# A change to a kernel

A Trainium2 kernel in raw Bass. Each change is traced through the code before it is run; then its result is given, and at the end why.

## The inputs

From the reference program:

~~~python
kernel_name = 'mk_lm_tower_d1_tok_ids512_r4_483175'
~~~

The reference program's inputs, by name, type and shape:

~~~text
x: int32 [2, 1024]
L0_tok_emb_table: float32 [125, 128]
L0_tok_conv_w: float32 [128, 4, 2]
L0_attn_Wq: float32 [512, 128]
L0_attn_Wk: float32 [512, 128]
L0_attn_Wv: float32 [512, 128]
L0_attn_Wo: float32 [128, 512]
L0_ffn_ln_g: float32 [128]
L0_ffn_ln_b: float32 [128]
L0_ffn_attn_w: float32 [128, 128]
L0_ffn_attn_b: float32 [128]
L0_ffn_gate_w: float32 [8, 128]
L0_ffn_fc1_w: float32 [8, 512, 128]
L0_ffn_fc1_b: float32 [8, 512]
L0_ffn_fc2_w: float32 [8, 128, 512]
L0_ffn_fc2_b: float32 [8, 128]
L0_ffn_next_w: float32 [128, 128]
L0_ffn_next_b: float32 [128]
~~~

## The kernel

This version passes the check below. Parts that the changes do not touch are left out, as marked.

~~~python
from contextlib import ExitStack
import concourse.bass as bass
from concourse import mybir
F32 = mybir.dt.float32
F32R = mybir.dt.float32r
I32 = mybir.dt.int32
ALU = mybir.AluOpType
ACT = mybir.ActivationFunctionType
AX = mybir.AxisListType
C = 128
B, S = 2, 1024
HEADS, D = 8, 64
PAIRS = HEADS // 2
STEPS = B * PAIRS
CHUNK = 128
NCH = B * S // CHUNK
KCH = S // CHUNK
GROUP = 4
NG = NCH // GROUP
E, HID = 8, 512
HC = HID // 128
DUOS = B * E // 2
TAPS = 2
EPS = 1e-5
SCALE = float(D) ** -0.5
BANK = 512
SLOTS = 3
UNITS = 2 * KCH
PARTS = KCH
TILES = KCH
CONV_BANK = (0, 1, 6, 7)
MAXES = [(v, qc, keys) for v in range(STEPS) for qc in range(KCH) for keys in range(2)]
AHEAD = 12
ROW_COUNT = 16 * 2 * GROUP
WARM_START = 24
VOCAB_ROWS = 128
EARLY_EXPERTS, LATE_EXPERTS = range(4), range(4, E)
LATE_FEATURES = ("features",)
PROLOGUE = ([("k", 0), ("q", 0)] + [("max", *m) for m in MAXES[:6]] + [LATE_FEATURES]
            + [("max", *m) for m in MAXES[6:AHEAD]])
VALUES_BEHIND = {("q", 0): (0, 1), ("max", *MAXES[2]): (2, 3, 4, 5), ("max", *MAXES[5]): (6, 7),
                 ("max", *MAXES[7]): (8, 9, 10, 11), ("max", *MAXES[10]): (12, 13, 14, 15)}
EXP_TABLE_BEHIND = ("max", *MAXES[6])
FFN_ITEMS = {(STEPS - 1, 0): [("wo",)], (STEPS - 1, 3): [("nt",)], (STEPS - 1, 5): [("xa",)], (STEPS - 1, 6): [("last den", 0)]}
PREFILLED = (2, 4, 6)
UNFILLED = ((0, 2, 0), (STEPS - 1, 4, 0), (STEPS - 1, 4, 1))
def units_of(s, part):
    return [(s, 2 * (part % 4) + i, part // 4) for i in range(2)]
def beside_values(s, part):
    items = []
    if part == 0 and s + 1 < STEPS:
        items += [("k", s + 1), ("q", s + 1)]
    if part == 3 and s > 0:
        items.append(("den", s - 1))
    return items + FFN_ITEMS.get((s, part), [])
def part_items(s, part):
    maxes = [("max", *m) for m in MAXES[AHEAD + 2 * (s * PARTS + part):][:2]]
    items = maxes[:1]
    items += [("exp", *u) for u in units_of(s, part)] + maxes[1:]
    beside = beside_values(s, part)
    items += beside
    if part % 4 < 3:
        items.append(("fill", *units_of(s, part + 1)[0]))
    if s > 0 or part > 0:
        items += [("pv", *u) for u in units_of(*divmod(s * PARTS + part - 1, PARTS))]
    if part == 0 and s > 0:
        items.append(("o", s - 1, 1))
    if part == 4:
        items += [("o", s, 0)] * (s + 1 < STEPS) + [("inv", s - 1)] * (s > 0)
    if s == STEPS - 1 and part in (1, 2, 3):
        items.append(("norms", part))
    return items
def step_items(s):
    items = [item for part in range(PARTS) for item in part_items(s, part)]
    if s == STEPS - 1:
        items += [("join",)] + [("pv", *u) for u in units_of(s, PARTS - 1)] + [("hidden",), ("last den", 1)]
    return items
NO_SLOT = ("join", "hidden", "pv", "o", "inv", "norms", "fill")
def numbered(items, first):
    n = first
    for item in items:
        if item[0] in NO_SLOT:
            yield item, None
        else:
            yield item, n
            n += 1
STEP_ITEMS = [step_items(s) for s in range(STEPS)]
FIRST = [len(PROLOGUE)]
for items_of_step in STEP_ITEMS:
    FIRST.append(FIRST[-1] + len([i for i in items_of_step if i[0] not in NO_SLOT]))
ALL_ITEMS = PROLOGUE + [i for items_of_step in STEP_ITEMS for i in items_of_step if i[0] not in NO_SLOT]
FIRST_SLOT, LATE_SLOT, SUMS_SLOT = ((FIRST[-1] - 3 + i) % SLOTS for i in range(3))
def unit(s, kc, half):
    return s * UNITS + half * KCH + kc
WHOLE_SLOT = ("exp", "max", "k", "q")
FILLED = [item[1:] for n, item in enumerate(ALL_ITEMS)
          if item[0] == "exp" and item[2] in PREFILLED and item[1:] not in UNFILLED and ALL_ITEMS[n - SLOTS][0] in WHOLE_SLOT]
def filled_up_to(turn):
    return len([u for u in FILLED if 2 * u[0] + u[2] <= turn])
def tile_added(s, kc):
    return s // 2 * (KCH - 1) + (kc - 1 if kc > 1 else kc + 1)
def sums_made(s, half):
    return s // 2 * (KCH - 1) + (KCH - 3 if (s, half) == (STEPS - 1, 1) else KCH - 1)
def build(nc, x, tables, w_in, wo_in, small_in, next_b, fc_in, out):
    VOCAB = VOCAB_ROWS
    with ExitStack() as ctx:
        def sem(name):
            return ctx.enter_context(nc.semaphore(name))
        def sb(name, shape, dt=F32, scope=ctx):
            return scope.enter_context(nc.sbuf_tensor(name, shape, dt))
        slots = [ctx.enter_context(nc.psum_tensor(f"slot{i}", [128, 2 * BANK], F32)) for i in range(SLOTS)]
        acc_o = ctx.enter_context(nc.psum_tensor("acc_o", [128, 2 * BANK], F32))
        def bank(k):
            t = slots[k // 2] if k < 2 * SLOTS else acc_o
            return t[:, (k % 2) * BANK:(k % 2 + 1) * BANK]
# ... lines 116 to 130 left out
        residual = sb("residual", [128, NCH, C])
        attn_out = sb("attn_out", [128, STEPS, S])
        v_all = sb("v_all", [128, STEPS, KCH, 2 * D])
# ... lines 134 to 138 left out
        with ExitStack() as att:
# ... lines 140 to 143 left out
            inv_flat = sb("inv_flat", [128, 2 * S // 128], F32, att)
            inv_sb = sb("inv_sb", [128, S], F32, att)
            def operands(p, scope):
                return [sb(f"{name}{p}", [128, S], F32R, scope) for name in ("q_round", "q_rest", "k_round", "k_rest", "max_rows_of")]
            probs = [sb(f"probs{i}", [128, 2, BANK], F32, att) for i in range(TILES)]
            half_maxes = sb("half_maxes", [128, 2, KCH, 2], F32, att)
            maxes = sb("maxes", [128, 2, KCH], F32R, att)
            max_planes = [sb(f"max_plane{i}", [128, 2 * BANK], F32, att) for i in range(2)]
            minus_rows = sb("minus_rows", [128, CHUNK], F32R, att)
            odd_operands = operands(1, att)
            with ExitStack() as early:
                xR = sb("xR", [C, B * S], F32R, early)
                xL = sb("xL", [C, B * S], F32R, early)
                q_round, q_rest, k_round, k_rest, max_rows_of = zip(operands(0, early), odd_operands)
                wR = sb("wR", [C, 2, PAIRS, 2 * D], F32R, early)
                wL = sb("wL", [C, 2, PAIRS, 2 * D], F32R, early)
            fc_late = sb("fc_late", [128, E - len(EARLY_EXPERTS), 2, HC, C], F32, att)
# ... lines 161 to 173 left out
        PAD = 2 * NCH * C
# ... lines 175 to 180 left out
        def expert(e):
            return fc_early[:, e] if e in EARLY_EXPERTS else fc_late[:, e - LATE_EXPERTS[0]]
# ... lines 183 to 195 left out
        v_filled, v_sb = sem("v_filled"), sem("v_sb")
# ... lines 197 to 201 left out
        exped = sem("exped")
        rounded = sem("rounded")
        split = sem("split")
        maxed = sem("maxed")
        max_joined = sem("max_joined")
        rows_loaded = sem("rows_loaded")
        rows_stored, plane_loaded, filled_in = sem("rows_stored"), sem("plane_loaded"), sem("filled_in")
        summed = [[sem(f"summed_{p}_{half}") for half in ("low", "high")] for p in ("even", "odd")]
        den_copied = sem("den_copied")
        o_copied = sem("o_copied")
# ... lines 212 to 217 left out
        h1_made = sem("h1_made")
# ... lines 219 to 224 left out
        wo_filled, nt_filled, xa_filled = sem("wo_filled"), sem("nt_filled"), sem("xa_filled")
# ... lines 226 to 228 left out
        def release(item):
            kind = item[0]
            if kind == "exp":
                return exped, unit(*item[1:]) + 1
            if kind in "qk":
                return split, 2 * item[1] + (1 if kind == "k" else 2)
            if kind == "max":
                return maxed, MAXES.index(item[1:]) + 1
            if kind == "features":
                return x_rest, NG
            if kind == "wo":
                return h1_made, 2
            if kind == "nt":
                return normT_made, 1
            if kind == "xa":
                return xa_made, 2
            return (inverted, STEPS + item[1]) if kind == "last den" else (den_copied, item[1] + 1)
        def head_rows(h):
            return slice(h * D, (h + 1) * D)
        last_pair = sums[STEPS % 2][0]
        duo_slots, late_slot = (slots[FIRST_SLOT], slots[SUMS_SLOT]), slots[LATE_SLOT]
        rows_dram = nc.dram_tensor("rows_scratch", [2, 2, BANK], F32, kind="Internal").ap()
        inv_dram = nc.dram_tensor("inv_scratch", [128, 2 * S // 128], F32, kind="Internal").ap()
        out_d = out.rearrange("b (j e p) c -> b j p e c", e=2, p=CHUNK)
        block = ctx.enter_context(nc.Block())
        @block.sync
        def _(sp):
# ... lines 256 to 274 left out
            def max_rows(v, half):
# ... lines 276 to 284 left out
                    for h in range(2):
                        sp.dma_start(max_rows_of[v % 2][h * D:h * D + 1, qc * CHUNK:(qc + 1) * CHUNK].bitcast(F32),
                                     maxes[:, h, qc:qc + 1].bitcast(F32)).then_inc(rows_loaded, 16)
                sp.wait_ge(rows_loaded, ROW_COUNT * (i + 1))
                if i > 1:
                    sp.wait_ge(plane_loaded, 16 * (i - 1))
                sp.dma_start(rows_dram[half], max_rows_of[v % 2][0:128:D, half * BANK:(half + 1) * BANK].bitcast(F32)).then_inc(rows_stored, 16)
                sp.wait_ge(rows_stored, 16 * i + 16)
                if i > 1:
                    sp.wait_ge(filled_in, filled_up_to(i - 2))
                sp.dma_start(max_planes[half][:, :], rows_dram[half:half + 1].rearrange("a h n -> a (h n)").partition_broadcast(128)
                             .rearrange("p a n -> p (a n)")).then_inc(plane_loaded, 16)
            def load_experts(which, loaded):
                for e in which:
                    sp.dma_start(expert(e), fc_in[e]).then_inc(loaded, 16)
# ... lines 300 to 302 left out
            for s in range(STEPS):
# ... lines 304 to 310 left out
                if s in (PAIRS, PAIRS + 1):
                    load_experts(early[s % PAIRS * 2:][:2], fc_loaded[0])
                elif s == STEPS - 2:
                    sp.wait_ge(split, 2 * STEPS)
                    load_experts(late[:2], fc_loaded[1])
            load_experts(late[2:], fc_loaded[1])
            for d in range(DUOS):
# ... lines 318 to 325 left out
        def _(pe):
# ... lines 327 to 345 left out
            def x_to_features(g, to):
                for j in range(GROUP):
                    last = pe.transpose(to[:, j * CHUNK:(j + 1) * CHUNK], x1[:, g * GROUP + j, :], ident[:, :])
                return last
# ... lines 350 to 364 left out
            def prep_item(item, slot):
                kind = item[0]
                if kind != "features":
                    v = item[1]
                    p = v % 2
                if kind in "qk":
                    w = "qk".index(kind)
                    for half in range(2):
                        if v == 0 and kind == "k":
                            pe.wait_ge(x_rest, half + 1)
                        cols = slice(v // PAIRS * S + half * BANK, v // PAIRS * S + (half + 1) * BANK)
                        for i, (ws, xs) in enumerate(((wR, xR), (wL, xR), (wR, xL))):
                            last = pe.matmul(slot[:, half * BANK:(half + 1) * BANK], ws[:, w, v % PAIRS, :], xs[:, cols],
                                             start=(i == 0), stop=(i == 2))
                elif kind == "features":
                    pe.wait_ge(x_late_normed, 1)
                    for g in range(NG // B, NG):
                        last = x_to_features(g, slot[:, g % (NG // B) * BANK:(g % (NG // B) + 1) * BANK])
                else:
                    _, _, qc, half = item
                    if qc == 0 and half == 0:
                        pe.wait_ge(rounded, 2 * v + 2)
                    for h in range(2):
                        last = pe.matmul(slot[:, h * BANK:(h + 1) * BANK],
                                         q_round[p][head_rows(h), qc * CHUNK:(qc + 1) * CHUNK],
                                         k_round[p][head_rows(h), half * BANK:(half + 1) * BANK], start=True, stop=True)
                last.then_inc(filled, 1)
            def wo_half(b, half, slot):
                for j in range(half * GROUP, (half + 1) * GROUP):
                    for r in range(PAIRS):
                        last = pe.matmul(slot[:, j * C:(j + 1) * C], attn_out[:, b * PAIRS + r, j * CHUNK:(j + 1) * CHUNK],
                                         woT[:, r, :], start=(r == 0), stop=(r == PAIRS - 1))
                return last
            def norm_transposed(b, slot):
                pe.wait_ge(n2_made, KCH * (b + 1))
                for j in range(KCH):
                    last = pe.transpose(slot[:, j * CHUNK:(j + 1) * CHUNK], normed2[:, j, :], ident[:, :])
                return last
# ... lines 403 to 412 left out
            def ffn_item(item, slot):
                kind = item[0]
                if kind == "wo":
                    pe.wait_ge(normalised, PAIRS)
                    pe.wait_ge(wo_loaded, 16)
                    wo_half(0, 0, slot)
                    last = wo_half(0, 1, slot)
                elif kind == "nt":
                    last = norm_transposed(0, slot)
                else:
# ... lines 423 to 425 left out
                last.then_inc(filled, 1)
            def scores(item, slot):
                _, s, kc, half = item
                p, keys, cols = s % 2, slice(kc * CHUNK, (kc + 1) * CHUNK), slice(half * BANK, (half + 1) * BANK)
                if kc == 0 and half == 0:
                    pe.wait_ge(split, 2 * s + 2)
                terms = [(k_round[p], q_round[p]), (k_round[p], q_rest[p]), (k_rest[p], q_round[p])]
                ahead = item[1:] in FILLED
                if not ahead:
                    terms.append((minus_rows, max_rows_of[p]))
                for i, (ks, qs) in enumerate(terms):
                    if i == 3 and kc == 0:
                        pe.wait_ge(rows_loaded, ROW_COUNT * (2 * s + half + 1))
                    for h in range(2):
                        stationary = ks[head_rows(h), :] if i == 3 else ks[head_rows(h), keys]
                        last = pe.matmul(slot[:, h * BANK:(h + 1) * BANK], stationary, qs[head_rows(h), cols],
                                         start=(i == 0 and not ahead), stop=(i == len(terms) - 1), skip_group_check=ahead)
                last.then_inc(filled, 1)
            def weigh_values(item):
                _, s, kc, half = item
                cols = slice(half * BANK, (half + 1) * BANK)
                pe.wait_ge(exped, unit(s, kc, half) + 1)
                if kc == 0 and s > 0:
                    pe.wait_ge(o_copied, 2 * s - 1 + half)
                for h in range(2):
                    last = pe.matmul(acc_o[head_rows(h), cols], v_all[:, s, kc, head_rows(h)],
                                     probs[unit(s, kc, half) % TILES][:, h, :], start=(kc == 0), stop=(kc == KCH - 1))
                last.then_inc(pv_done, 1)
            def denominators(s, slot):
                for half in range(2):
                    pe.wait_ge(summed[s % 2][half], sums_made(s, half))
                for half in range(2):
                    for h in range(2):
                        quad = 32 * (2 * h + half)
                        last = pe.matmul(slot[quad:quad + 32, 0:BANK], ones[:, 0:32], sums[s % 2][half][:, h, :], start=True, stop=True)
                last.then_inc(filled, 1)
# ... lines 462 to 473 left out
            def hidden(d):
                if d == 0:
                    for loaded, experts in zip(fc_loaded, (EARLY_EXPERTS, LATE_EXPERTS)):
                        pe.wait_ge(loaded, 16 * len(experts))
                    pe.wait_ge(*release(ALL_ITEMS[-3]))
                    pe.wait_ge(xa_made, 2)
                elif d == 1:
                    pe.wait_ge(inverted, STEPS + 1)
# ... lines 482 to 519 left out
            for s in range(STEPS):
                for item, n in numbered(STEP_ITEMS[s], FIRST[s]):
# ... lines 522 to 524 left out
                        hidden(0)
                    if n is None:
                        continue
                    slot = slots[n % SLOTS]
                    if item[0] == "exp" and item[1:] in FILLED:
                        pe.wait_ge(filled_in, FILLED.index(item[1:]) + 1)
                    else:
                        pe.wait_ge(*release(ALL_ITEMS[n - SLOTS]))
                    if item[0] == "exp":
                        scores(item, slot)
                    elif item[0] == "den":
# ... lines 536 to 541 left out
                        prep_item(item, slot)
            def late_wo(half):
                pe.wait_ge(last_normalised, half + 1)
                wo_half(1, half, late_slot).then_inc(wo_filled, 1)
            pe.wait_ge(*release(ALL_ITEMS[-2]))
            pe.wait_ge(normalised, STEPS - 1)
            late_wo(0)
            second(0)
# ... lines 550 to 568 left out
        def _(act):
# ... lines 570 to 578 left out
            def x_round(g, source):
                act.copy(xR[:, g * BANK:(g + 1) * BANK], source).then_inc(x_rounded, 1)
# ... lines 581 to 595 left out
                act.wait_ge(xt_filled, g + 1)
                x_round(g, bank(CONV_BANK[g]))
            def act_item(item, n):
                kind, slot = item[0], slots[n % SLOTS]
                if kind == "exp":
                    _, s, kc, half = item
                    u = unit(s, kc, half)
                    act.wait_ge(filled, n + 1)
                    if u >= TILES:
                        act.wait_ge(pv_done, u - TILES + 1)
                        before = (u - TILES) // UNITS
                        act.wait_ge(summed[before % 2][1 - half], tile_added(before, kc))
                    act.activation(probs[u % TILES][:, :, :].rearrange("p h n -> p (h n)"), slot[:, :],
                                   ACT.Exp, scale=SCALE).then_inc(exped, 1)
                elif kind == "features":
                    act.wait_ge(filled, n + 1)
                    for g in range(NG // B, NG):
                        x_round(g, slot[:, g % (NG // B) * BANK:(g % (NG // B) + 1) * BANK])
                elif kind in "qk":
                    act.wait_ge(filled, n + 1)
                    act.copy((q_round if kind == "q" else k_round)[item[1] % 2][:, :], slot[:, :]).then_inc(rounded, 1)
                elif kind == "den":
                    act.wait_ge(filled, n + 1)
                    if item[1] > 0:
                        act.wait_ge(den_spread, 16 * item[1])
                    act.copy(den_sb[:, :], slot[:, 0:BANK]).then_inc(den_copied, 1)
                elif kind == "nt":
                    act.wait_ge(filled, n + 1)
                    norm_t(0, slot)
                elif kind == "xa":
                    act.wait_ge(filled, n + 1)
                    for half in range(2):
                        xa_copy(0, half, slot)
            def ln_sqrt(b):
                act.wait_ge(ln_aggr, KCH * (b + 1))
                act.activation(std[:, 0, :], mv[:, :, 1], ACT.Sqrt, bias=eps[:, 0:1]).then_inc(ln_std, 1)
                act.activation(std[:, 1, :], mv[:, :, 1], ACT.Sqrt, scale=1.0 + EPS,
                               bias=eps_squared[:, 0:1]).then_inc(ln_std, 1)
# ... lines 634 to 644 left out
            def value_copy(t):
                b, kc = divmod(t, KCH)
                act.wait_ge(v_filled, t + 1)
                act.copy(v_all[:, b * PAIRS:(b + 1) * PAIRS, kc, :],
                         bank(6 + t % 2).rearrange("p (r d) -> p r d", r=PAIRS)).then_inc(v_sb, 1)
            def fill(unit_item):
                _, s, kc, half = unit_item
                n = ALL_ITEMS.index(("exp", s, kc, half))
                act.wait_ge(*release(ALL_ITEMS[n - SLOTS]))
                act.wait_ge(plane_loaded, 16 * (2 * s + half) + 16)
                act.activation(slots[n % SLOTS][:, :], max_planes[half][:, :], ACT.Copy, scale=-1.0).then_inc(filled_in, 1)
            def o_copy(s, half):
                cols = slice(half * BANK, (half + 1) * BANK)
                if s == 0 and half == 0:
                    act.wait_ge(residual_made, NG)
                act.wait_ge(pv_done, unit(s, KCH - 1, half) + 1)
                act.copy(attn_out[:, s, cols], acc_o[:, cols]).then_inc(o_copied, 1)
            for n, item in enumerate(PROLOGUE):
                act_item(item, n)
                if n == 1:
# ... lines 665 to 669 left out
                    value_copy(t)
            for s in range(STEPS):
                for item, n in numbered(STEP_ITEMS[s], FIRST[s]):
                    if item[0] == "fill" and item[1:] in FILLED:
                        fill(item)
                    elif item[0] == "o":
                        o_copy(item[1], item[2])
                    elif item == ("norms", 1):
                        ln_sqrt(0)
# ... lines 679 to 700 left out
            def late_norm_t():
                act.wait_ge(nt_filled, 1)
                norm_t(1, late_slot)
# ... lines 704 to 723 left out
        def _(dve):
# ... lines 725 to 753 left out
            def x_rests(g, source):
                dve.wait_ge(x_rounded, g + 1)
                dve.tensor_tensor(xL[:, g * BANK:(g + 1) * BANK], source,
                                  xR[:, g * BANK:(g + 1) * BANK].bitcast(F32), ALU.subtract).then_inc(x_rest, 1)
            def weight_rests(w):
                dve.wait_ge(weights_sb, 2 - w)
                dve.tensor_tensor(wL[:, w, :, :], raw_w[:, w],
                                  wR[:, w, :, :].bitcast(F32), ALU.subtract).then_inc(w_rest, 1)
            def dve_item(item, n):
                kind, slot = item[0], slots[n % SLOTS]
                if kind == "features":
                    for g in range(NG // B, NG):
                        x_rests(g, slot[:, g % (NG // B) * BANK:(g % (NG // B) + 1) * BANK])
                elif kind in "qk":
                    v = item[1]
                    whole, rest = (q_round, q_rest) if kind == "q" else (k_round, k_rest)
                    dve.wait_ge(rounded, 2 * v + (1 if kind == "k" else 2))
                    dve.tensor_tensor(rest[v % 2][:, :], slot[:, :], whole[v % 2][:, :].bitcast(F32),
                                      ALU.subtract).then_inc(split, 1)
                elif kind == "max":
                    _, v, qc, keys = item
                    dve.wait_ge(filled, n + 1)
# ... lines 776 to 784 left out
                        dve.reduce_max(maxes[:, :, own], half_maxes[:, :, own, :], AX.X).then_inc(max_joined, 1)
                elif kind == "wo":
                    dve.wait_ge(filled, n + 1)
                    for half in range(2):
                        add_and_stats(0, half, slot)
                elif kind == "last den":
                    half = item[1]
                    cols = slice(half * BANK, (half + 1) * BANK)
                    dve.wait_ge(filled, n + 1)
                    dve.reciprocal(attn_out[:, STEPS - 1, cols], slot[:, 0:BANK]).then_inc(inverted, 1)
                    dve.wait_ge(inverted, STEPS + half)
                    dve.wait_ge(pv_done, unit(STEPS - 1, KCH - 1, half) + 1)
                    dve.tensor_tensor(attn_out[:, STEPS - 1, cols], acc_o[:, cols], attn_out[:, STEPS - 1, cols],
                                      ALU.mult).then_inc(last_normalised, 1)
            def join_last_pair():
                dve.wait_ge(den_copied, STEPS - 1)
                dve.wait_ge(exped, unit(STEPS - 1, KCH - 1, 1) + 1)
                dve.tensor_tensor(last_pair[:, :, :], probs[KCH - 2][:, :, :], probs[KCH - 1][:, :, :], ALU.add).then_inc(joined, 1)
            def invert(s):
                dve.wait_ge(den_spread, s * 16 + 16)
                dve.reciprocal(inv_flat[:, :], den_flat[:, :]).then_inc(inverted, 1)
            def add_and_stats(b, half, slot):
                own = range(half * GROUP, (half + 1) * GROUP)
                chunks = slice(b * KCH + half * GROUP, b * KCH + (half + 1) * GROUP)
                if b == 0 and half == 0:
                    dve.wait_ge(residual_made, NG)
                if b == 1 and half == 0:
                    dve.wait_ge(n1_made, KCH)
                dve.tensor_tensor(residual[:, chunks, :], slot[:, half * BANK:(half + 1) * BANK]
                                  .rearrange("p (t c) -> p t c", c=C), residual[:, chunks, :], ALU.add).then_inc(h1_made, 1)
                dve.wait_ge(h1_made, 2 * b + half + 1)
                for j in own:
                    dve.bn_stats(stats[:, j, :], residual[:, b * KCH + j, :]).then_inc(ln_stats, 1)
                for j in own:
                    dve.wait_ge(ln_stats, b * KCH + j + 1)
                    dve.bn_aggr(mv[:, j, :], stats[:, j, :]).then_inc(ln_aggr, 1)
# ... lines 821 to 871 left out
            def z_bias(d):
                dve.wait_ge(z_filled, d + 1)
                if d >= 2:
                    dve.wait_ge(z_made, d - 1)
                dve.tensor_tensor(z_pre[d % 2],
                                  acc_o[:, (d % 2) * BANK + 2 * CHUNK:(d % 2 + 1) * BANK].rearrange("p (e c) -> p e c", e=2),
                                  next_b_row[:, :].unsqueeze(1).broadcast_to([128, 2, C]), ALU.add).then_inc(z_biased, 1)
            def late_add_and_stats(half):
                dve.wait_ge(wo_filled, half + 1)
                add_and_stats(1, half, late_slot)
            late_add_and_stats(0)
            y_bias(0)
            z_bias(0)
# ... lines 885 to 969 left out
_OUT = ((2, 1024, 128), "float32")
# ... lines 971 to 992 left out
def kernel(**inputs):
# ... lines 994 to 998 left out
    for name, a in laid_out(inputs).items():
        arrays[f"in_{name}"] = a
        args.append(nc.dram_tensor(f"in_{name}", a.shape, mybir.dt.from_np(a.dtype), kind="ExternalInput").ap())
    args.append(nc.dram_tensor("out_h", _OUT[0], mybir.dt.from_np(np.dtype(_OUT[1])), kind="ExternalOutput").ap())
# ... lines 1003 to 1006 left out
~~~

## The check

Each version is built for the chip and then run in the instruction-level simulator with its race detector on. The run must end, and the outputs must be finite and agree with the reference within bounds. A version can fail by a data race, a semaphore race, a deadlock, NaN or inf, wrong values, a read of memory that it has not written, or a refusal by the build. The simulator fills memory that was never written with NaN and refuses most reads of bytes that still belong to an earlier tile.

## Change 1, to the kernel above

~~~diff
--- before.py
+++ after.py
@@ -30,7 +30,7 @@
 TILES = KCH
 CONV_BANK = (0, 1, 6, 7)
 MAXES = [(v, qc, keys) for v in range(STEPS) for qc in range(KCH) for keys in range(2)]
-AHEAD = 12
+AHEAD = 10
 ROW_COUNT = 16 * 2 * GROUP
 WARM_START = 24
 VOCAB_ROWS = 128
@@ -39,28 +39,26 @@
 PROLOGUE = ([("k", 0), ("q", 0)] + [("max", *m) for m in MAXES[:6]] + [LATE_FEATURES]
             + [("max", *m) for m in MAXES[6:AHEAD]])
 VALUES_BEHIND = {("q", 0): (0, 1), ("max", *MAXES[2]): (2, 3, 4, 5), ("max", *MAXES[5]): (6, 7),
-                 ("max", *MAXES[7]): (8, 9, 10, 11), ("max", *MAXES[10]): (12, 13, 14, 15)}
+                 ("max", *MAXES[7]): (8, 9, 10, 11), ("max", *MAXES[9]): (12, 13, 14, 15)}
 EXP_TABLE_BEHIND = ("max", *MAXES[6])
-FFN_ITEMS = {(STEPS - 1, 0): [("wo",)], (STEPS - 1, 3): [("nt",)], (STEPS - 1, 5): [("xa",)], (STEPS - 1, 6): [("last den", 0)]}
-PREFILLED = (2, 4, 6)
-UNFILLED = ((0, 2, 0), (STEPS - 1, 4, 0), (STEPS - 1, 4, 1))
+FFN_ITEMS = {(STEPS - 1, 0): [("wo", 1)], (STEPS - 1, 3): [("nt",)], (STEPS - 1, 5): [("xa",)], (STEPS - 1, 6): [("last den", 0)]}
+def chunk_of(kc):
+    return kc // 2 + kc % 2 * (KCH // 2)
 def units_of(s, part):
     return [(s, 2 * (part % 4) + i, part // 4) for i in range(2)]
-def beside_values(s, part):
-    items = []
-    if part == 0 and s + 1 < STEPS:
-        items += [("k", s + 1), ("q", s + 1)]
+def side_item(s, part):
+    if s == STEPS - 1 and part == 0:
+        return [("wo", 0)]
+    if s + 1 < STEPS and part in (0, 1, 2, 4):
+        return [{0: ("k", s + 1, 0), 1: ("k", s + 1, 1), 2: ("q", s + 1, 0), 4: ("q", s + 1, 1)}[part]]
+    return []
+def part_items(s, part):
+    maxes = [("max", *m) for m in MAXES[AHEAD + 2 * (s * PARTS + part):][:2]]
+    items = maxes[:1] + side_item(s, part)
+    items += [("exp", *u) for u in units_of(s, part)] + maxes[1:]
     if part == 3 and s > 0:
         items.append(("den", s - 1))
-    return items + FFN_ITEMS.get((s, part), [])
-def part_items(s, part):
-    maxes = [("max", *m) for m in MAXES[AHEAD + 2 * (s * PARTS + part):][:2]]
-    items = maxes[:1]
-    items += [("exp", *u) for u in units_of(s, part)] + maxes[1:]
-    beside = beside_values(s, part)
-    items += beside
-    if part % 4 < 3:
-        items.append(("fill", *units_of(s, part + 1)[0]))
+    items += FFN_ITEMS.get((s, part), [])
     if s > 0 or part > 0:
         items += [("pv", *u) for u in units_of(*divmod(s * PARTS + part - 1, PARTS))]
     if part == 0 and s > 0:
@@ -75,7 +73,7 @@
     if s == STEPS - 1:
         items += [("join",)] + [("pv", *u) for u in units_of(s, PARTS - 1)] + [("hidden",), ("last den", 1)]
     return items
-NO_SLOT = ("join", "hidden", "pv", "o", "inv", "norms", "fill")
+NO_SLOT = ("join", "hidden", "pv", "o", "inv", "norms")
 def numbered(items, first):
     n = first
     for item in items:
@@ -89,14 +87,18 @@
 for items_of_step in STEP_ITEMS:
     FIRST.append(FIRST[-1] + len([i for i in items_of_step if i[0] not in NO_SLOT]))
 ALL_ITEMS = PROLOGUE + [i for items_of_step in STEP_ITEMS for i in items_of_step if i[0] not in NO_SLOT]
-FIRST_SLOT, LATE_SLOT, SUMS_SLOT = ((FIRST[-1] - 3 + i) % SLOTS for i in range(3))
+FIRST_SLOT, LATE_SLOT, SUMS_SLOT = range(SLOTS)
+SIDE = SLOTS
+def place(item):
+    if item[0] == "exp":
+        return item[2] % 2
+    return SUMS_SLOT if item[0] in ("max", "nt", "xa", "last den") else SIDE
+PLACES = [n % SLOTS for n in range(len(PROLOGUE))] + [place(item) for item in ALL_ITEMS[len(PROLOGUE):]]
+def item_before(n):
+    held = [m for m in range(n) if PLACES[m] == PLACES[n]]
+    return ALL_ITEMS[held[-1]] if held else None
 def unit(s, kc, half):
     return s * UNITS + half * KCH + kc
-WHOLE_SLOT = ("exp", "max", "k", "q")
-FILLED = [item[1:] for n, item in enumerate(ALL_ITEMS)
-          if item[0] == "exp" and item[2] in PREFILLED and item[1:] not in UNFILLED and ALL_ITEMS[n - SLOTS][0] in WHOLE_SLOT]
-def filled_up_to(turn):
-    return len([u for u in FILLED if 2 * u[0] + u[2] <= turn])
 def tile_added(s, kc):
     return s // 2 * (KCH - 1) + (kc - 1 if kc > 1 else kc + 1)
 def sums_made(s, half):
@@ -144,17 +146,18 @@
             inv_flat = sb("inv_flat", [128, 2 * S // 128], F32, att)
             inv_sb = sb("inv_sb", [128, S], F32, att)
             def operands(p, scope):
-                return [sb(f"{name}{p}", [128, S], F32R, scope) for name in ("q_round", "q_rest", "k_round", "k_rest", "max_rows_of")]
+                steps = [sb(f"{name}{p}", [128, 2 * (KCH // 2 - 1) * CHUNK], F32R, scope) for name in ("k_step_round", "k_step_rest")]
+                return steps + [sb(f"k_rest{p}", [128, 2 * CHUNK], F32R, scope)] + [sb(f"{name}{p}", [128, S], F32R, scope) for name in ("q_round", "q_rest", "k_round", "max_rows_of")]
             probs = [sb(f"probs{i}", [128, 2, BANK], F32, att) for i in range(TILES)]
             half_maxes = sb("half_maxes", [128, 2, KCH, 2], F32, att)
             maxes = sb("maxes", [128, 2, KCH], F32R, att)
-            max_planes = [sb(f"max_plane{i}", [128, 2 * BANK], F32, att) for i in range(2)]
+            k_before = sb("k_before", [128, (KCH // 2 - 1) * CHUNK], F32, att)
             minus_rows = sb("minus_rows", [128, CHUNK], F32R, att)
             odd_operands = operands(1, att)
             with ExitStack() as early:
                 xR = sb("xR", [C, B * S], F32R, early)
                 xL = sb("xL", [C, B * S], F32R, early)
-                q_round, q_rest, k_round, k_rest, max_rows_of = zip(operands(0, early), odd_operands)
+                k_step_round, k_step_rest, k_rest, q_round, q_rest, k_round, max_rows_of = zip(operands(0, early), odd_operands)
                 wR = sb("wR", [C, 2, PAIRS, 2 * D], F32R, early)
                 wL = sb("wL", [C, 2, PAIRS, 2 * D], F32R, early)
             fc_late = sb("fc_late", [128, E - len(EARLY_EXPERTS), 2, HC, C], F32, att)
@@ -205,7 +208,7 @@
         maxed = sem("maxed")
         max_joined = sem("max_joined")
         rows_loaded = sem("rows_loaded")
-        rows_stored, plane_loaded, filled_in = sem("rows_stored"), sem("plane_loaded"), sem("filled_in")
+        k_copied, step_rounded, step_partly, step_split = (sem(n) for n in ("k_copied", "step_rounded", "step_partly", "step_split"))
         summed = [[sem(f"summed_{p}_{half}") for half in ("low", "high")] for p in ("even", "odd")]
         den_copied = sem("den_copied")
         o_copied = sem("o_copied")
@@ -231,23 +234,30 @@
             if kind == "exp":
                 return exped, unit(*item[1:]) + 1
             if kind in "qk":
-                return split, 2 * item[1] + (1 if kind == "k" else 2)
+                return split, pieces_before(item) + (len(item[2:]) or 2)
             if kind == "max":
                 return maxed, MAXES.index(item[1:]) + 1
             if kind == "features":
                 return x_rest, NG
             if kind == "wo":
-                return h1_made, 2
+                return h1_made, item[1] + 1
             if kind == "nt":
                 return normT_made, 1
             if kind == "xa":
                 return xa_made, 2
             return (inverted, STEPS + item[1]) if kind == "last den" else (den_copied, item[1] + 1)
+        def pieces_before(item):
+            return 4 * item[1] + 2 * (item[0] == "q") + sum(item[2:])
+        def pieces_of(item, slot):
+            return [(piece, slot[:, i * BANK:(i + 1) * BANK]) for i, piece in enumerate(item[2:] or (0, 1))]
+        def place_of(n):
+            return slots[PLACES[n]] if PLACES[n] < SLOTS else acc_o[:, BANK:2 * BANK]
+        def out_bank(s, half):
+            return acc_o[:, BANK:2 * BANK] if (s, half) == (STEPS - 1, 1) else acc_o[:, 0:BANK]
         def head_rows(h):
             return slice(h * D, (h + 1) * D)
         last_pair = sums[STEPS % 2][0]
         duo_slots, late_slot = (slots[FIRST_SLOT], slots[SUMS_SLOT]), slots[LATE_SLOT]
-        rows_dram = nc.dram_tensor("rows_scratch", [2, 2, BANK], F32, kind="Internal").ap()
         inv_dram = nc.dram_tensor("inv_scratch", [128, 2 * S // 128], F32, kind="Internal").ap()
         out_d = out.rearrange("b (j e p) c -> b j p e c", e=2, p=CHUNK)
         block = ctx.enter_context(nc.Block())
@@ -285,15 +295,6 @@
                     for h in range(2):
                         sp.dma_start(max_rows_of[v % 2][h * D:h * D + 1, qc * CHUNK:(qc + 1) * CHUNK].bitcast(F32),
                                      maxes[:, h, qc:qc + 1].bitcast(F32)).then_inc(rows_loaded, 16)
-                sp.wait_ge(rows_loaded, ROW_COUNT * (i + 1))
-                if i > 1:
-                    sp.wait_ge(plane_loaded, 16 * (i - 1))
-                sp.dma_start(rows_dram[half], max_rows_of[v % 2][0:128:D, half * BANK:(half + 1) * BANK].bitcast(F32)).then_inc(rows_stored, 16)
-                sp.wait_ge(rows_stored, 16 * i + 16)
-                if i > 1:
-                    sp.wait_ge(filled_in, filled_up_to(i - 2))
-                sp.dma_start(max_planes[half][:, :], rows_dram[half:half + 1].rearrange("a h n -> a (h n)").partition_broadcast(128)
-                             .rearrange("p a n -> p (a n)")).then_inc(plane_loaded, 16)
             def load_experts(which, loaded):
                 for e in which:
                     sp.dma_start(expert(e), fc_in[e]).then_inc(loaded, 16)
@@ -311,7 +312,7 @@
                 if s in (PAIRS, PAIRS + 1):
                     load_experts(early[s % PAIRS * 2:][:2], fc_loaded[0])
                 elif s == STEPS - 2:
-                    sp.wait_ge(split, 2 * STEPS)
+                    sp.wait_ge(split, 4 * STEPS)
                     load_experts(late[:2], fc_loaded[1])
             load_experts(late[2:], fc_loaded[1])
             for d in range(DUOS):
@@ -369,30 +370,30 @@
                     p = v % 2
                 if kind in "qk":
                     w = "qk".index(kind)
-                    for half in range(2):
+                    for half, piece in pieces_of(item, slot):
                         if v == 0 and kind == "k":
                             pe.wait_ge(x_rest, half + 1)
                         cols = slice(v // PAIRS * S + half * BANK, v // PAIRS * S + (half + 1) * BANK)
                         for i, (ws, xs) in enumerate(((wR, xR), (wL, xR), (wR, xL))):
-                            last = pe.matmul(slot[:, half * BANK:(half + 1) * BANK], ws[:, w, v % PAIRS, :], xs[:, cols],
-                                             start=(i == 0), stop=(i == 2))
+                            last = pe.matmul(piece, ws[:, w, v % PAIRS, :], xs[:, cols], start=(i == 0), stop=(i == 2))
                 elif kind == "features":
                     pe.wait_ge(x_late_normed, 1)
                     for g in range(NG // B, NG):
                         last = x_to_features(g, slot[:, g % (NG // B) * BANK:(g % (NG // B) + 1) * BANK])
                 else:
                     _, _, qc, half = item
-                    if qc == 0 and half == 0:
-                        pe.wait_ge(rounded, 2 * v + 2)
+                    if qc % GROUP == 0 and half == 0:
+                        pe.wait_ge(rounded, 4 * v + 3 + qc // GROUP)
                     for h in range(2):
                         last = pe.matmul(slot[:, h * BANK:(h + 1) * BANK],
                                          q_round[p][head_rows(h), qc * CHUNK:(qc + 1) * CHUNK],
                                          k_round[p][head_rows(h), half * BANK:(half + 1) * BANK], start=True, stop=True)
                 last.then_inc(filled, 1)
-            def wo_half(b, half, slot):
+            def wo_half(b, half, to):
                 for j in range(half * GROUP, (half + 1) * GROUP):
+                    own = slice((j - half * GROUP) * C, (j - half * GROUP + 1) * C)
                     for r in range(PAIRS):
-                        last = pe.matmul(slot[:, j * C:(j + 1) * C], attn_out[:, b * PAIRS + r, j * CHUNK:(j + 1) * CHUNK],
+                        last = pe.matmul(to[:, own], attn_out[:, b * PAIRS + r, j * CHUNK:(j + 1) * CHUNK],
                                          woT[:, r, :], start=(r == 0), stop=(r == PAIRS - 1))
                 return last
             def norm_transposed(b, slot):
@@ -415,8 +416,7 @@
                 if kind == "wo":
                     pe.wait_ge(normalised, PAIRS)
                     pe.wait_ge(wo_loaded, 16)
-                    wo_half(0, 0, slot)
-                    last = wo_half(0, 1, slot)
+                    last = wo_half(0, item[1], slot)
                 elif kind == "nt":
                     last = norm_transposed(0, slot)
                 else:
@@ -426,29 +426,33 @@
                 last.then_inc(filled, 1)
             def scores(item, slot):
                 _, s, kc, half = item
-                p, keys, cols = s % 2, slice(kc * CHUNK, (kc + 1) * CHUNK), slice(half * BANK, (half + 1) * BANK)
+                p, cols = s % 2, slice(half * BANK, (half + 1) * BANK)
                 if kc == 0 and half == 0:
-                    pe.wait_ge(split, 2 * s + 2)
-                terms = [(k_round[p], q_round[p]), (k_round[p], q_rest[p]), (k_rest[p], q_round[p])]
-                ahead = item[1:] in FILLED
-                if not ahead:
-                    terms.append((minus_rows, max_rows_of[p]))
-                for i, (ks, qs) in enumerate(terms):
+                    pe.wait_ge(split, 4 * s + 4)
+                if kc < 2:
+                    whole, rest = slice(chunk_of(kc) * CHUNK, (chunk_of(kc) + 1) * CHUNK), slice(kc * CHUNK, (kc + 1) * CHUNK)
+                    terms = [(k_round[p], whole, q_round[p]), (k_round[p], whole, q_rest[p]), (k_rest[p], rest, q_round[p]),
+                             (minus_rows, slice(0, CHUNK), max_rows_of[p])]
+                else:
+                    at = (chunk_of(kc) - kc % 2 - 1) * CHUNK
+                    own = slice(at, at + CHUNK)
+                    terms = [(k_step_round[p], own, q_round[p]), (k_step_round[p], own, q_rest[p]), (k_step_rest[p], own, q_round[p])]
+                for i, (ks, keys, qs) in enumerate(terms):
                     if i == 3 and kc == 0:
                         pe.wait_ge(rows_loaded, ROW_COUNT * (2 * s + half + 1))
                     for h in range(2):
-                        stationary = ks[head_rows(h), :] if i == 3 else ks[head_rows(h), keys]
-                        last = pe.matmul(slot[:, h * BANK:(h + 1) * BANK], stationary, qs[head_rows(h), cols],
-                                         start=(i == 0 and not ahead), stop=(i == len(terms) - 1), skip_group_check=ahead)
+                        last = pe.matmul(slot[:, h * BANK:(h + 1) * BANK], ks[head_rows(h), keys], qs[head_rows(h), cols],
+                                         start=(i == 0 and kc < 2), stop=(i == len(terms) - 1), skip_group_check=(kc > 1))
                 last.then_inc(filled, 1)
             def weigh_values(item):
                 _, s, kc, half = item
-                cols = slice(half * BANK, (half + 1) * BANK)
                 pe.wait_ge(exped, unit(s, kc, half) + 1)
-                if kc == 0 and s > 0:
-                    pe.wait_ge(o_copied, 2 * s - 1 + half)
+                if (s, kc, half) == (STEPS - 1, 0, 1):
+                    pe.wait_ge(den_copied, STEPS - 1)
+                elif kc == 0 and s + half > 0:
+                    pe.wait_ge(o_copied, 2 * s + half)
                 for h in range(2):
-                    last = pe.matmul(acc_o[head_rows(h), cols], v_all[:, s, kc, head_rows(h)],
+                    last = pe.matmul(out_bank(s, half)[head_rows(h), :], v_all[:, s, chunk_of(kc), head_rows(h)],
                                      probs[unit(s, kc, half) % TILES][:, h, :], start=(kc == 0), stop=(kc == KCH - 1))
                 last.then_inc(pv_done, 1)
             def denominators(s, slot):
@@ -475,7 +479,7 @@
                 if d == 0:
                     for loaded, experts in zip(fc_loaded, (EARLY_EXPERTS, LATE_EXPERTS)):
                         pe.wait_ge(loaded, 16 * len(experts))
-                    pe.wait_ge(*release(ALL_ITEMS[-3]))
+                    pe.wait_ge(exped, unit(STEPS - 1, KCH - 2, 1) + 1)
                     pe.wait_ge(xa_made, 2)
                 elif d == 1:
                     pe.wait_ge(inverted, STEPS + 1)
@@ -525,11 +529,11 @@
                         hidden(0)
                     if n is None:
                         continue
-                    slot = slots[n % SLOTS]
-                    if item[0] == "exp" and item[1:] in FILLED:
-                        pe.wait_ge(filled_in, FILLED.index(item[1:]) + 1)
+                    slot, held = place_of(n), item_before(n)
+                    if held:
+                        pe.wait_ge(*release(held))
                     else:
-                        pe.wait_ge(*release(ALL_ITEMS[n - SLOTS]))
+                        pe.wait_ge(v_sb, NCH)
                     if item[0] == "exp":
                         scores(item, slot)
                     elif item[0] == "den":
@@ -542,8 +546,8 @@
                         prep_item(item, slot)
             def late_wo(half):
                 pe.wait_ge(last_normalised, half + 1)
-                wo_half(1, half, late_slot).then_inc(wo_filled, 1)
-            pe.wait_ge(*release(ALL_ITEMS[-2]))
+                wo_half(1, half, late_slot[:, half * BANK:(half + 1) * BANK]).then_inc(wo_filled, 1)
+            pe.wait_ge(exped, unit(STEPS - 1, KCH - 1, 1) + 1)
             pe.wait_ge(normalised, STEPS - 1)
             late_wo(0)
             second(0)
@@ -596,7 +600,7 @@
                 act.wait_ge(xt_filled, g + 1)
                 x_round(g, bank(CONV_BANK[g]))
             def act_item(item, n):
-                kind, slot = item[0], slots[n % SLOTS]
+                kind, slot = item[0], place_of(n)
                 if kind == "exp":
                     _, s, kc, half = item
                     u = unit(s, kc, half)
@@ -613,7 +617,13 @@
                         x_round(g, slot[:, g % (NG // B) * BANK:(g % (NG // B) + 1) * BANK])
                 elif kind in "qk":
                     act.wait_ge(filled, n + 1)
-                    act.copy((q_round if kind == "q" else k_round)[item[1] % 2][:, :], slot[:, :]).then_inc(rounded, 1)
+                    whole = (q_round if kind == "q" else k_round)[item[1] % 2]
+                    for half, piece in pieces_of(item, slot):
+                        if kind == "k":
+                            if 2 * item[1] + half > 0:
+                                act.wait_ge(step_split, 2 * item[1] + half)
+                            act.copy(k_before[:, :], piece[:, 0:BANK - CHUNK]).then_inc(k_copied, 1)
+                        act.copy(whole[:, half * BANK:(half + 1) * BANK], piece).then_inc(rounded, 1)
                 elif kind == "den":
                     act.wait_ge(filled, n + 1)
                     if item[1] > 0:
@@ -647,18 +657,12 @@
                 act.wait_ge(v_filled, t + 1)
                 act.copy(v_all[:, b * PAIRS:(b + 1) * PAIRS, kc, :],
                          bank(6 + t % 2).rearrange("p (r d) -> p r d", r=PAIRS)).then_inc(v_sb, 1)
-            def fill(unit_item):
-                _, s, kc, half = unit_item
-                n = ALL_ITEMS.index(("exp", s, kc, half))
-                act.wait_ge(*release(ALL_ITEMS[n - SLOTS]))
-                act.wait_ge(plane_loaded, 16 * (2 * s + half) + 16)
-                act.activation(slots[n % SLOTS][:, :], max_planes[half][:, :], ACT.Copy, scale=-1.0).then_inc(filled_in, 1)
             def o_copy(s, half):
                 cols = slice(half * BANK, (half + 1) * BANK)
                 if s == 0 and half == 0:
                     act.wait_ge(residual_made, NG)
                 act.wait_ge(pv_done, unit(s, KCH - 1, half) + 1)
-                act.copy(attn_out[:, s, cols], acc_o[:, cols]).then_inc(o_copied, 1)
+                act.copy(attn_out[:, s, cols], out_bank(s, half)).then_inc(o_copied, 1)
             for n, item in enumerate(PROLOGUE):
                 act_item(item, n)
                 if n == 1:
@@ -670,9 +674,7 @@
                     value_copy(t)
             for s in range(STEPS):
                 for item, n in numbered(STEP_ITEMS[s], FIRST[s]):
-                    if item[0] == "fill" and item[1:] in FILLED:
-                        fill(item)
-                    elif item[0] == "o":
+                    if item[0] == "o":
                         o_copy(item[1], item[2])
                     elif item == ("norms", 1):
                         ln_sqrt(0)
@@ -760,16 +762,19 @@
                 dve.tensor_tensor(wL[:, w, :, :], raw_w[:, w],
                                   wR[:, w, :, :].bitcast(F32), ALU.subtract).then_inc(w_rest, 1)
             def dve_item(item, n):
-                kind, slot = item[0], slots[n % SLOTS]
+                kind, slot = item[0], place_of(n)
                 if kind == "features":
                     for g in range(NG // B, NG):
                         x_rests(g, slot[:, g % (NG // B) * BANK:(g % (NG // B) + 1) * BANK])
-                elif kind in "qk":
-                    v = item[1]
-                    whole, rest = (q_round, q_rest) if kind == "q" else (k_round, k_rest)
-                    dve.wait_ge(rounded, 2 * v + (1 if kind == "k" else 2))
-                    dve.tensor_tensor(rest[v % 2][:, :], slot[:, :], whole[v % 2][:, :].bitcast(F32),
-                                      ALU.subtract).then_inc(split, 1)
+                elif kind == "q":
+                    p = item[1] % 2
+                    for half, piece in pieces_of(item, slot):
+                        cols = slice(half * BANK, (half + 1) * BANK)
+                        dve.wait_ge(rounded, 4 * item[1] + 3 + half)
+                        dve.tensor_tensor(q_rest[p][:, cols], piece, q_round[p][:, cols].bitcast(F32), ALU.subtract).then_inc(split, 1)
+                elif kind == "k":
+                    for half, piece in pieces_of(item, slot):
+                        key_steps(item[1], half, piece)
                 elif kind == "max":
                     _, v, qc, keys = item
                     dve.wait_ge(filled, n + 1)
@@ -785,8 +790,7 @@
                         dve.reduce_max(maxes[:, :, own], half_maxes[:, :, own, :], AX.X).then_inc(max_joined, 1)
                 elif kind == "wo":
                     dve.wait_ge(filled, n + 1)
-                    for half in range(2):
-                        add_and_stats(0, half, slot)
+                    add_and_stats(0, item[1], slot)
                 elif kind == "last den":
                     half = item[1]
                     cols = slice(half * BANK, (half + 1) * BANK)
@@ -794,8 +798,22 @@
                     dve.reciprocal(attn_out[:, STEPS - 1, cols], slot[:, 0:BANK]).then_inc(inverted, 1)
                     dve.wait_ge(inverted, STEPS + half)
                     dve.wait_ge(pv_done, unit(STEPS - 1, KCH - 1, half) + 1)
-                    dve.tensor_tensor(attn_out[:, STEPS - 1, cols], acc_o[:, cols], attn_out[:, STEPS - 1, cols],
+                    dve.tensor_tensor(attn_out[:, STEPS - 1, cols], out_bank(STEPS - 1, half), attn_out[:, STEPS - 1, cols],
                                       ALU.mult).then_inc(last_normalised, 1)
+            def key_steps(v, half, piece):
+                p, count = v % 2, 2 * v + half + 1
+                width = BANK - CHUNK
+                own, first = slice(half * width, (half + 1) * width), slice(half * CHUNK, (half + 1) * CHUNK)
+                later, before = piece[:, CHUNK:BANK], k_before[:, :]
+                dve.wait_ge(k_copied, count)
+                dve.wait_ge(rounded, 4 * v + half + 1)
+                dve.tensor_tensor(k_step_round[p][:, own], later, before, ALU.subtract).then_inc(step_rounded, 1)
+                dve.wait_ge(step_rounded, count)
+                dve.tensor_tensor(later, later, k_step_round[p][:, own].bitcast(F32), ALU.subtract).then_inc(step_partly, 1)
+                dve.wait_ge(step_partly, count)
+                dve.tensor_tensor(k_step_rest[p][:, own], later, before, ALU.subtract).then_inc(step_split, 1)
+                dve.tensor_tensor(k_rest[p][:, first], piece[:, 0:CHUNK], k_round[p][:, half * BANK:half * BANK + CHUNK].bitcast(F32),
+                                  ALU.subtract).then_inc(split, 1)
             def join_last_pair():
                 dve.wait_ge(den_copied, STEPS - 1)
                 dve.wait_ge(exped, unit(STEPS - 1, KCH - 1, 1) + 1)
@@ -803,14 +821,14 @@
             def invert(s):
                 dve.wait_ge(den_spread, s * 16 + 16)
                 dve.reciprocal(inv_flat[:, :], den_flat[:, :]).then_inc(inverted, 1)
-            def add_and_stats(b, half, slot):
+            def add_and_stats(b, half, source):
                 own = range(half * GROUP, (half + 1) * GROUP)
                 chunks = slice(b * KCH + half * GROUP, b * KCH + (half + 1) * GROUP)
                 if b == 0 and half == 0:
                     dve.wait_ge(residual_made, NG)
                 if b == 1 and half == 0:
                     dve.wait_ge(n1_made, KCH)
-                dve.tensor_tensor(residual[:, chunks, :], slot[:, half * BANK:(half + 1) * BANK]
+                dve.tensor_tensor(residual[:, chunks, :], source
                                   .rearrange("p (t c) -> p t c", c=C), residual[:, chunks, :], ALU.add).then_inc(h1_made, 1)
                 dve.wait_ge(h1_made, 2 * b + half + 1)
                 for j in own:
@@ -878,7 +896,7 @@
                                   next_b_row[:, :].unsqueeze(1).broadcast_to([128, 2, C]), ALU.add).then_inc(z_biased, 1)
             def late_add_and_stats(half):
                 dve.wait_ge(wo_filled, half + 1)
-                add_and_stats(1, half, late_slot)
+                add_and_stats(1, half, late_slot[:, half * BANK:(half + 1) * BANK])
             late_add_and_stats(0)
             y_bias(0)
             z_bias(0)
~~~

### Trace

1. Hunks in order.
 - AHEAD goes 12→10. VALUES_BEHIND moves to MAXES[9]. The fill items go. k and q items split into halves, and so does wo. `chunk_of` permutes key chunks.
 - PLACES, `place` and `item_before` replace `n % SLOTS`. SIDE is bank 7 (`acc_o[:, BANK:2*BANK]`).
 - SBUF: `max_planes` goes. `k_before`, `k_step_round`, `k_step_rest` and a short `k_rest` arrive.
 - Semaphores: `rows_stored`, `plane_loaded` and `filled_in` go. `k_copied`, `step_rounded`, `step_partly` and `step_split` arrive.
 - sync: the plane DMAs and the wait on `rows_loaded` go. The `split` threshold becomes 4*STEPS.
 - tensor: projections by piece, scores accumulated over kc, `out_bank`, new hidden and late waits.
 - scalar and vector: piecewise copies, `key_steps`, and `add_and_stats` on a bank.

2. Key order. `chunk_of` gives kc 0..7 → 0,4,1,5,2,6,3,7. Slot 0 takes chunks 0,1,2,3 and slot 1 takes 4,5,6,7. `at` gives kc=2→0, 4→128, 6→256, 3→384, 5→512, 7→640. `key_steps` writes 0:384 for half 0 and 384:768 for half 1, as chunk minus the chunk before. The indices agree. kc<2 uses `k_rest` at kc*128, matching `first`. `v_all` is read at `chunk_of(kc)`, so values match keys, and the denominator sum does not care about order.

3. Is the accumulation intact? kc 0 and 1 use start=True, later ones start=False. After the prologue only exp items have place 0 or 1; max, nt, xa and last den take slot 2. Nothing printed clears the bits between. Each head has its own bank, so one head's start does not clear the other's. The PSUM page of the Trainium skill states that a non-first matmul adds where bits are set and that a synchronised mid-group read is allowed. The minus-max term enters once at kc 0/1 and persists. Each new half restarts at kc 0. The values are right.

4. Slot waits for scores. For kc=2, `item_before` is exp kc=0, so PE waits `exped` ≥ unit+1 before adding. At the first step the prologue has 13 items (n=0..12): exp(0,0,0) in place 0 follows n=12 (max 9), exp(0,1,0) follows n=10 (max 7), and max 10 in place 2 follows n=11 (max 8). Each `maxed` release matches its last reader.

5. Bank 7 at its first use: k(1,0) has no holder, so `pe.wait_ge(v_sb, NCH)` waits for all 16 value copies from banks 6/7. MAXES[9] is in the new prologue, so copies 12..15 are still issued.

6. Piece counts. Item ("k",0) releases at `split` 2, ("q",0) at 4, (k,1,0) at 5, (q,7,1) at 28+2+1+1=32. `rounded`: k half 0 waits 4v+1, half 1 4v+2, q 4v+3 and 4v+4, matching four scalar copies per v. Scores wait 4s+4. Maxes wait 4v+3 at qc=0 (both k halves and q half 0) and 4v+4 at qc=4. max index 16 (v=1) is in part 3, after q(1,0) in part 2; index 24 is in part 7, after q(1,1) in part 4.

7. `key_steps` hazards. k_before is written by scalar and waited on by `k_copied` 2v+half+1. Reuse waits `step_split` 2v+half: 1 for (0, half 1), 2 for k(1,0). Vector's first op reads PSUM `later`, its in-place op waits `step_rounded`, and the third waits `step_partly`. Both scalar reads of the bank precede the first vector op through `rounded`. Could PE see stale k_step_rest, since it waits only on `split`? A later vector instruction carries that increment, and the PSUM page states VectorE queues are strict FIFO. Operands are one PSUM and one SBUF input, and the PSUM write is 4-byte, so both are legal. Algebra: (k_c − round) − k_before is the rest of the step.

8. Operand reuse. k(s+1) overwrites parity (s+1)%2, last read by step s-1's scores and maxes. Scalar waits `filled` of the k item, a PE matmul after those reads; the tensor page has matmuls completing in program order. Vector's k_step writes sit behind `rounded`.

9. Output bank 6 is now shared by both halves. o copies count o(0,0)=1, o(0,1)=2, o(1,0)=3. pv(s,0,1) waits 2s+1 and pv(s,0,0) waits 2s, each naming the copy just before. o(s,0) is in part 4 and pv(s,0,1) in part 5, so there is no cycle. In the last step half 1 uses bank 7 and waits `den_copied` 7; den(6) at part 3 is the last side item, after wo 0 and wo 1 (h1_made 2). Last den reads `out_bank` accordingly.

10. Side order in a middle step: k half 0, k half 1, q half 0, den(s-1), q half 1. den waits q's `split`; q half 1 waits `den_copied` s. Pieces are consumed on scalar and vector in item order, so no circular wait appears in the printed lines. wo 0 in step 7 waits `normalised` 4, whose inverse for pair 3 is in step 4.

11. Removing `sp.wait_ge(rows_loaded, ROW_COUNT*(i+1))`: can DMAs of group i+1 satisfy PE's wait for group i? Group 1's last max is index 15, at step 0 part 2, after PE waited 128 at exp(0,0,0). Group 2's last is 23 at part 6, after the 256 wait in part 4. Group 3's last is 31 at step 1 part 2, after the 384 wait. If the join is per group of four chunks, every new increment follows the older wait. The sync waits and the join condition are partly left out; the printed `own` slice fits a group join. This stays the main residual risk.

12. Tail. FIRST/LATE/SUMS are 0/1/2. hidden(0) waits exp(7,6,1) in slot 0, late_wo waits exp(7,7,1) in slot 1, and d=1 waits `inverted` 9 for slot 2. Last den 0 follows xa (xa_made 2); last den 1 follows `inverted` 8. `wo_half` uses offsets 0..384 inside a one-bank slice, and `add_and_stats` reads that same bank.

13. SBUF. Operands grow from 20480 to 6144+1024+16384=23552 bytes per parity, +6144 in all. Planes drop 8192 and k_before adds 1536. Net −512, so the peak does not grow. fc_late (16384 bytes) overlays exactly xR and xL, and its load waits `split` 32, after the last projection. Layouts of later overlays are left out.

14. Weighing. No printed line yields a fault. The riskiest new access is the in-place vector write of bank 7 between scalar's reads and PE's next write, closed by `rounded` before it and the `split` release after it. Next is the `rows_loaded` sharing, closed by max order if the join is per group. The forecast is that the check is met.

Verdict before the run: it passes the check (chance of passing: 79 in 100).

### Result

The version passed the check. It also gave the right result on a Trainium2 chip.

## Why change 1 passed

A near version failed with a data race:

~~~text
PsumBankConflict: PSUM bank conflict (core 0): DVE READ(slot0) and the earlier Activation READ(slot0) both use PSUM bank 0, partitions 0-31, and nothing orders them: the earlier instruction is Activation instruction #18 and engine DVE is only synchronized with Activation instructions through #17.
Prior Instruction I-2751 : ACT TensorCopy out=[dt.float32r@k_round0_set:[[1024, 128], [1, 512]]] in=[dt.float32@slot0_set:[[1024, 128], [1, 512]]]  update:S[rounded]++1
[cut]
~~~

From that version to this one:

~~~diff
--- before.py
+++ after.py
@@ -807,6 +807,6 @@
                 later, before = piece[:, CHUNK:BANK], k_before[:, :]
                 dve.wait_ge(k_copied, count)
+                dve.wait_ge(rounded, 4 * v + half + 1)
                 dve.tensor_tensor(k_step_round[p][:, own], later, before, ALU.subtract).then_inc(step_rounded, 1)
-                dve.wait_ge(rounded, 4 * v + half + 1)
                 dve.wait_ge(step_rounded, count)
                 dve.tensor_tensor(later, later, k_step_round[p][:, own].bitcast(F32), ALU.subtract).then_inc(step_partly, 1)
~~~

The easiest break is in `key_steps`. Scalar reads the projection bank twice. `act.copy(k_before[:, :], ...)` increments `k_copied`, then `act.copy(whole[...], piece)` increments `rounded`. Vector's first subtraction reads `piece[:, CHUNK:BANK]` of the same bank. `k_copied` covers only the first Scalar copy. `dve.wait_ge(rounded, 4 * v + half + 1)` before that subtraction covers the second.

The near version had this wait one line lower, behind the first subtraction. Its message names the second copy, `out=...k_round0_set` with 512 columns from `slot0_set`, incrementing `rounded`. Vector was synchronized only through Scalar instruction #17, and the copy is #18. The 512-column copy of bank 0 is the first half of `("k", 0)`. The printed part of the message does not show the Vector instruction, but the first subtraction is the only one that the diff puts behind the wait.

Both accesses are reads, and no byte changes. The rule comes from the message and from the Trainium skill's PSUM page: two engines on one bank and quadrant collide, reads against reads included. That page reports error 1004 and mostly wrong read data on trn2. The near version on a chip: not run.

After the wait, the in-place write of `later` is also safe, since both Scalar reads are done, and `split` releases the bank to PE.

The trace in hindsight. Step 7 decided it: "Both scalar reads of the bank precede the first vector op through `rounded`", which is exactly what the near version lacked, and step 14 ranked a neighbouring access first: it named the in-place write of bank 7, while the near version failed on a read of bank 0, before any write. Recounted and agreeing: 13 prologue items, `split` 5 and 32, `rounded` 4v+3 and 4v+4, max 15 in part 2, and the net −512 bytes. Step 11 guessed the join per group of four chunks, and steps 10, 12 and 13 leaned on left-out lines. Step 7 took Vector's FIFO queue as covering `k_step_rest`; the page states queue order, so completion is an inference. The pass shows that no race was reported in these places, and the chip run gave right values.

To carry over. When a change makes one engine read a PSUM bank twice before another engine touches it, check that the other engine's first access, even a read, is ordered after the last of those reads, as here by a wait on its increment.
